# A change to a kernel

A Trainium2 kernel in Tile for eight cores. Each change is traced through the code before it is run; then its result is given, and at the end why.

## The inputs

The reference program's inputs, by name, type and shape, before any split over the cores:

~~~text
x: bfloat16 [10000, 128]
adj: bfloat16 [10000, 10000]
L0_gnn_item_feat: bfloat16 [10000, 128]
L0_gnn_W_item: bfloat16 [128, 128]
L0_gnn_b_item: bfloat16 [128]
L0_gnn_W_user: bfloat16 [128, 128]
L0_gnn_b_user: bfloat16 [128]
L0_ffn_Wr: bfloat16 [128, 8]
L0_ffn_br: bfloat16 [8]
L0_ffn_ln_g: bfloat16 [8, 128]
L0_ffn_ln_b: bfloat16 [8, 128]
L0_ffn_W1: bfloat16 [8, 128, 512]
L0_ffn_b1: bfloat16 [8, 512]
L0_ffn_W2: bfloat16 [8, 512, 128]
L0_ffn_b2: bfloat16 [8, 128]
~~~

## The kernel

This version passes the check below.

~~~python
import concourse.bass as bass
from concourse import mybir
from concourse.masks import make_identity
BF = mybir.dt.bfloat16
F32 = mybir.dt.float32
U32 = mybir.dt.uint32
ACTF = mybir.ActivationFunctionType
OP = mybir.AluOpType
ET = mybir.EngineType
ALL = ("core_a", "core_b", "hbm")
NR = 1250
NRAW = 3
NAT = 2
P = 125
NCH = 10
NB = 39
GW = NB * 64
REM = 4 * GW
D = 128
E = 8
H = 512
EPS = 1e-5
def input_shard_spec():
    return {"x": (ALL, None), "adj": (ALL, None)}
def kernel(tc, ins, outs):
    nc = tc.nc
    x, adj, item = ins["x"], ins["adj"], ins["L0_gnn_item_feat"]
    w_item, b_item = ins["L0_gnn_W_item"], ins["L0_gnn_b_item"]
    w_user, b_user = ins["L0_gnn_W_user"], ins["L0_gnn_b_user"]
    wr, br = ins["L0_ffn_Wr"], ins["L0_ffn_br"]
    ln_g, ln_b = ins["L0_ffn_ln_g"], ins["L0_ffn_ln_b"]
    w1, b1, w2, b2 = ins["L0_ffn_W1"], ins["L0_ffn_b1"], ins["L0_ffn_W2"], ins["L0_ffn_b2"]
    out = outs[0]
    adj_v = adj[:, :].rearrange("(p c) j -> p c j", c=NCH)
    with (
        tc.sbuf_pool(name="const", bufs=1) as cp,
        tc.sbuf_pool(name="work", bufs=3) as wp,
        tc.sbuf_pool(name="small", bufs=2) as sp,
        tc.psum_pool(name="zp", bufs=2) as zp,
        tc.psum_pool(name="hp", bufs=2) as hp,
        tc.psum_pool(name="yp", bufs=2) as yp,
        tc.psum_pool(name="mp", bufs=2) as mp,
        tc.manual_schedule(engines={ET.PE, ET.Activation, ET.DVE, ET.SP, ET.Pool}),
    ):
        raws = [cp.tile([128, 4, GW], BF, name=f"raw{i}") for i in range(NRAW)]
        ats = [cp.tile([128, NB, 128, 2], BF, name=f"at{i}") for i in range(NAT)]
        for i in range(NRAW):
            (nc.vector if i < 2 else nc.gpsimd).memset(raws[i][:, 3, :], 0.0)
        itm = cp.tile([128, NB, 258], BF, name="itm")
        nc.gpsimd.memset(itm[:, :, 0:1], 1.0)
        nc.gpsimd.memset(itm[:, :, 257:258], 1.0)
        ident = cp.tile([128, 128], BF, name="ident")
        make_identity(nc, ident[:])
        def load_item(b0, b1):
            for g in range(4):
                nc.sync.dma_start(
                    out=itm[32 * g : 32 * g + 32, b0:b1, 1:257],
                    in_=item[g * GW + 64 * b0 : g * GW + 64 * b1, :].rearrange("(b r q) d -> r b (q d)", r=32, q=2),
                )
        def load(c, b0=0, b1=NB):
            r = raws[c % NRAW]
            for g in range(4):
                s = adj_v[:, c, g * GW + 64 * b0 : g * GW + 64 * b1]
                nc.sync.dma_start(
                    out=r[32 * g : 32 * g + 32, 0:3, 64 * b0 : 64 * b1], in_=s[0:96].rearrange("(t u) j -> u t j", u=32)
                )
                nc.sync.dma_start(out=r[32 * g : 32 * g + 29, 3, 64 * b0 : 64 * b1], in_=s[96:125])
        def transp(c, t, b0=0, b1=NB):
            v = ats[c % NAT][:].bitcast(F32).rearrange("p b u o -> p b (u o)")
            nc.vector.transpose(
                v[:, b0:b1, 32 * t : 32 * t + 32], raws[c % NRAW][:, t, 64 * b0 : 64 * b1].bitcast(F32)
            )
        xs = cp.tile([P, NCH, D], BF, name="xs")
        nc.scalar.dma_start(out=xs[:], in_=x[:, :].rearrange("(p c) d -> p c d", c=NCH))
        wi_n = cp.tile([128, 128], BF, name="wi_n")
        nc.scalar.dma_start(out=wi_n[:], in_=w_item[:, :])
        wu_n = cp.tile([128, 128], BF, name="wu_n")
        nc.scalar.dma_start(out=wu_n[:], in_=w_user[:, :])
        arem = cp.tile([P, NCH, 16], BF, name="arem")
        nc.scalar.dma_start(out=arem[:], in_=adj_v[:, :, REM : REM + 16])
        itr = cp.tile([16, 130], BF, name="itr")
        nc.gpsimd.memset(itr[:, 0:1], 1.0)
        nc.gpsimd.memset(itr[:, 129:130], 0.0)
        nc.scalar.dma_start(out=itr[:, 1:129], in_=item[REM : REM + 16, :])
        bi_bc = cp.tile([128, D], BF, name="bi_bc")
        nc.scalar.dma_start(out=bi_bc[:], in_=b_item[:].partition_broadcast(128))
        bu_bc = cp.tile([128, D], BF, name="bu_bc")
        nc.scalar.dma_start(out=bu_bc[:], in_=b_user[:].partition_broadcast(128))
        br_bc = cp.tile([128, E], BF, name="br_bc")
        nc.scalar.dma_start(out=br_bc[:], in_=br[:].partition_broadcast(128))
        wr_s = cp.tile([128, E], BF, name="wr_s")
        nc.scalar.dma_start(out=wr_s[:], in_=wr[:, :])
        b2_s = cp.tile([E, D], BF, name="b2_s")
        nc.scalar.dma_start(out=b2_s[:], in_=b2[:, :])
        lng_n = cp.tile([E, D], BF, name="lng_n")
        nc.scalar.dma_start(out=lng_n[:], in_=ln_g[:, :])
        lnb_n = cp.tile([E, D], BF, name="lnb_n")
        nc.scalar.dma_start(out=lnb_n[:], in_=ln_b[:, :])
        b1_t = cp.tile([128, E, 4], BF, name="b1_t")
        nc.scalar.dma_start(out=b1_t[:], in_=b1[:, :].rearrange("e (p c) -> p e c", c=4))
        HB = 20
        load_item(0, HB)
        load(0, 0, HB)
        load_item(HB, NB)
        load(0, HB, NB)
        w1_s = cp.tile([128, E, H], BF, name="w1_s")
        nc.sync.dma_start(out=w1_s[:], in_=w1[:, :, :].rearrange("e d h -> d e h"))
        w2_s = cp.tile([128, E, 4, D], BF, name="w2_s")
        nc.sync.dma_start(out=w2_s[:], in_=w2[:, :, :].rearrange("e (p c) d -> p e c d", c=4))
        for c in range(1, NRAW):
            load(c)
        iota8 = cp.tile([128, E], F32, name="iota8")
        nc.gpsimd.iota(iota8[:], [[1, E]], base=0, channel_multiplier=0, allow_small_or_imprecise_dtypes=True)
        mhalf = cp.tile([128, NCH], F32, name="mhalf")
        nc.gpsimd.memset(mhalf[:], -0.5)
        def mtile(shape, dt):
            return mp.tile(shape, dt, name="m")
        wiT = cp.tile([128, 128], BF, name="wiT")
        wuT = cp.tile([128, 128], BF, name="wuT")
        lngT = cp.tile([128, E], F32, name="lngT")
        lnbT = cp.tile([128, E], BF, name="lnbT")
        for dst, src, k in ((wiT, wi_n, 128), (wuT, wu_n, 128), (lngT, lng_n, E), (lnbT, lnb_n, E)):
            ps = mtile([128, 128], BF)
            nc.tensor.transpose(ps[:, :k], src[:], ident[:k, :k])
            nc.scalar.copy(dst[:], ps[:, :k])
        aremT = cp.tile([16, NCH, 128], BF, name="aremT")
        for c0 in (0, 5):
            ps = mtile([16, 5, 128], BF)
            for c in range(5):
                nc.tensor.transpose(ps[:, c, :P], arem[:, c0 + c, :], ident[:P, :P])
            nc.scalar.copy(aremT[:, c0 : c0 + 5, :P], ps[:, :, :P])
        st0 = cp.tile([P, NCH, 6], F32, name="st0")
        mv0 = cp.tile([P, NCH, 2], F32, name="mv0")
        for c in range(NCH):
            nc.vector.bn_stats(st0[:, c, :], xs[:, c, :])
        for c in range(NCH):
            nc.vector.bn_aggr(mv0[:, c, :], st0[:, c, :])
        r0 = cp.tile([P, NCH], F32, name="r0")
        nc.gpsimd.tensor_scalar(out=r0[:], in0=mv0[:, :, 1], scalar1=EPS, scalar2=None, op0=OP.add)
        nc.gpsimd.tensor_tensor(out=r0[:], in0=r0[:], in1=mhalf[:P, :], op=OP.pow)
        for t in range(4):
            transp(0, t, 0, HB)
        ub = cp.tile([P, NCH, D], F32, name="ub")
        def user_part(c):
            xf = sp.tile([P, D], F32, name="xf")
            nc.gpsimd.tensor_scalar(
                out=xf[:], in0=xs[:, c, :], scalar1=mv0[:, c, 0:1], scalar2=r0[:, c : c + 1],
                op0=OP.subtract, op1=OP.mult,
            )
            hl = sp.tile([P, 2, D], BF, name="hl0")
            nc.gpsimd.tensor_copy(hl[:, 0, :], xf[:])
            nc.gpsimd.tensor_tensor(out=hl[:, 1, :], in0=xf[:], in1=hl[:, 0, :], op=OP.subtract)
            ps = mtile([128, 2, 128], BF)
            for i in range(2):
                nc.tensor.transpose(ps[:, i, :P], hl[:, i, :], ident[:P, :P])
            xT = sp.tile([128, 2, P], BF, name="xT0")
            nc.scalar.copy(xT[:], ps[:, :, :P])
            pu = mtile([P, D], F32)
            for i in range(2):
                nc.tensor.matmul(pu[:], xT[:, i, :], wuT[:], start=(i == 0), stop=(i == 1))
            nc.vector.tensor_tensor(out=ub[:, c, :], in0=pu[:], in1=bu_bc[:P, :], op=OP.add)
        w1p = cp.tile([128, E, 4, 128], BF, name="w1p")
        b1p = cp.tile([128, E * 4], F32, name="b1p")
        def prep_w1(e):
            wv = w1_s[:, e, :].rearrange("d (p c) -> d c p", c=4)
            nc.gpsimd.tensor_scalar(
                out=w1p[:, e, :, :], in0=wv, scalar1=lngT[:, e : e + 1], scalar2=None, op0=OP.mult
            )
        def prep_b1():
            pb = mtile([128, E * 4], F32)
            for e in range(E):
                wv = w1_s[:, e, :].rearrange("d (p c) -> d c p", c=4)
                for k in range(4):
                    nc.tensor.matmul(pb[:, 4 * e + k : 4 * e + k + 1], wv[:, k, :], lnbT[:, e : e + 1], start=True, stop=True)
            nc.vector.tensor_tensor(out=b1p[:], in0=pb[:], in1=b1_t[:].rearrange("p e c -> p (e c)"), op=OP.add)
        zs = [None] * NCH
        def agg_gen(c):
            z = zp.tile([P, 130], F32, name="z")
            zs[c] = z
            at = ats[c % NAT]
            nc.tensor.matmul(z[:, :], aremT[:, c, :P], itr[:], start=True, stop=False)
            for b in range(NB):
                nc.tensor.matmul(z[:, 0:129], at[:, b, 0:P, 0], itm[:, b, 0:129], start=False, stop=False)
                yield
                nc.tensor.matmul(z[:, 1:130], at[:, b, 0:P, 1], itm[:, b, 129:258], start=False, stop=(b == NB - 1))
                yield
        def take(g, n):
            if g is None:
                return
            for _ in range(n):
                if next(g, 0) == 0:
                    return
        outb = cp.tile([128, NCH, D], BF, name="outb")
        S = [dict() for _ in range(NCH)]
        def post0(c):
            s, z = S[c], zs[c]
            hl = s["hl"] = sp.tile([P, 2, D], BF, name="hl")
            nc.scalar.copy(hl[:, 0, :], z[:, 1:129])
            rs = sp.tile([P, 1], F32, name="rs")
            nc.vector.tensor_scalar(out=rs[:], in0=z[:, 0:1], scalar1=z[:, 129:130], scalar2=None, op0=OP.add)
            nc.vector.tensor_tensor(out=hl[:, 1, :], in0=z[:, 1:129], in1=hl[:, 0, :], op=OP.subtract)
            t0 = s["t0"] = sp.tile([P, D], F32, name="t0")
            nc.gpsimd.tensor_scalar(out=t0[:], in0=bi_bc[:P, :], scalar1=rs[:], scalar2=None, op0=OP.mult)
            nc.gpsimd.tensor_tensor(out=t0[:], in0=t0[:], in1=ub[:, c, :], op=OP.add)
        def post1(c):
            s = S[c]
            ps = mtile([128, 2, 128], BF)
            for i in range(2):
                nc.tensor.transpose(ps[:, i, :P], s["hl"][:, i, :], ident[:P, :P])
            zT = s["zT"] = sp.tile([128, 2, P], BF, name="zT")
            nc.scalar.copy(zT[:], ps[:, :, :P])
        def post2(c):
            s = S[c]
            pre = mtile([P, D], F32)
            for i in range(2):
                nc.tensor.matmul(pre[:], s["zT"][:, i, :], wiT[:], start=(i == 0), stop=(i == 1))
            t = sp.tile([P, D], F32, name="t")
            nc.vector.tensor_tensor(out=t[:], in0=pre[:], in1=s["t0"][:], op=OP.add)
            x1 = s["x1"] = sp.tile([P, D], F32, name="x1", bufs=3)
            nc.vector.scalar_tensor_tensor(out=x1[:], in0=t[:], scalar=0.0, in1=xs[:, c, :], op0=OP.max, op1=OP.add)
            st = sp.tile([P, 6], F32, name="st")
            nc.vector.bn_stats(st[:], x1[:])
            mv = sp.tile([P, 2], F32, name="mv")
            nc.vector.bn_aggr(mv[:], st[:])
            q = sp.tile([P, 2], F32, name="q")
            nc.gpsimd.tensor_scalar(out=q[:, 0:1], in0=mv[:, 1:2], scalar1=EPS, scalar2=None, op0=OP.add)
            nc.gpsimd.tensor_scalar(out=q[:, 1:2], in0=mv[:, 1:2], scalar1=1.0 + EPS, scalar2=EPS * EPS, op0=OP.mult, op1=OP.add)
            r = sp.tile([P, 2], F32, name="r")
            nc.gpsimd.tensor_tensor(out=r[:], in0=q[:], in1=mhalf[:P, 0:2], op=OP.pow)
            xf = sp.tile([P, D], F32, name="xf1")
            nc.vector.tensor_scalar(
                out=xf[:], in0=x1[:], scalar1=mv[:, 0:1], scalar2=r[:, 1:2], op0=OP.subtract, op1=OP.mult
            )
            ir = s["ir"] = sp.tile([P, 1], F32, name="ir")
            nc.gpsimd.tensor_scalar(out=ir[:], in0=q[:, 1:2], scalar1=r[:, 1:2], scalar2=r[:, 0:1], op0=OP.mult, op1=OP.mult)
            xh = s["xh"] = sp.tile([P, 2, D], BF, name="xh")
            nc.scalar.copy(xh[:, 0, :], xf[:])
            nc.gpsimd.tensor_tensor(out=xh[:, 1, :], in0=xf[:], in1=xh[:, 0, :], op=OP.subtract)
        def post3(c):
            s = S[c]
            ps = mtile([128, 2, 128], BF)
            for i in range(2):
                nc.tensor.transpose(ps[:, i, :P], s["xh"][:, i, :], ident[:P, :P])
            xT = s["xT"] = sp.tile([128, 2, P], BF, name="xT")
            nc.scalar.copy(xT[:], ps[:, :, :P])
        def post4(c):
            s = S[c]
            lg = mtile([P, E], F32)
            for i in range(2):
                nc.tensor.matmul(lg[:], s["xT"][:, i, :], wr_s[:], start=(i == 0), stop=(i == 1))
            l = sp.tile([P, E], F32, name="l")
            nc.vector.scalar_tensor_tensor(out=l[:], in0=lg[:], scalar=s["ir"][:], in1=br_bc[:P, :], op0=OP.mult, op1=OP.add)
            m8 = sp.tile([P, E], F32, name="m8")
            i8 = sp.tile([P, E], U32, name="i8")
            nc.vector.max(m8[:], l[:])
            nc.vector.max_index(i8[:], m8[:], l[:])
            dd = sp.tile([P, 1], F32, name="dd")
            nc.gpsimd.tensor_tensor(out=dd[:], in0=m8[:, 0:1], in1=m8[:, 1:2], op=OP.subtract)
            th = sp.tile([P, 1], F32, name="th")
            nc.scalar.activation(th[:], dd[:], ACTF.Tanh, scale=0.5)
            idf = sp.tile([P, 2], F32, name="idf")
            nc.gpsimd.tensor_copy(idf[:], i8[:, 0:2])
            wa = sp.tile([P, 2], F32, name="wa")
            nc.gpsimd.tensor_scalar(out=wa[:, 0:1], in0=th[:], scalar1=0.5, scalar2=0.5, op0=OP.mult, op1=OP.add)
            nc.gpsimd.tensor_scalar(out=wa[:, 1:2], in0=th[:], scalar1=-0.5, scalar2=0.5, op0=OP.mult, op1=OP.add)
            o = sp.tile([P, 2, E], F32, name="o")
            for i in range(2):
                nc.gpsimd.tensor_scalar(
                    out=o[:, i, :], in0=iota8[:P, :], scalar1=idf[:, i : i + 1], scalar2=wa[:, i : i + 1], op0=OP.is_equal, op1=OP.mult
                )
            w = s["w"] = sp.tile([P, E], F32, name="w", bufs=3)
            nc.gpsimd.tensor_tensor(out=w[:], in0=o[:, 0, :], in1=o[:, 1, :], op=OP.add)
            wb = s["wb"] = sp.tile([P, E], BF, name="wb")
            nc.gpsimd.tensor_copy(wb[:], w[:])
        def post5(c):
            s = S[c]
            ps = mtile([E, 128], BF)
            nc.tensor.transpose(ps[:, :P], s["wb"][:], ident[:P, :P])
            wT = s["wT"] = sp.tile([E, P], BF, name="wT")
            nc.scalar.copy(wT[:], ps[:, :P])
        def post6(c):
            s = S[c]
            pb2 = mtile([P, D], F32)
            nc.tensor.matmul(pb2[:], s["wT"][:], b2_s[:], start=True, stop=True)
            acc = s["acc"] = sp.tile([P, D], F32, name="acc", bufs=3)
            nc.vector.tensor_tensor(out=acc[:], in0=pb2[:], in1=s["x1"][:], op=OP.add)
        def mm1(c, e):
            s = S[c]
            h = hp.tile([128, 4, P], F32, name="h")
            hT = s["hT", e] = wp.tile([128, 4, P], BF, name="hT")
            for k in range(4):
                nc.tensor.matmul(h[:, k, :], w1p[:, e, k, :], s["xT"][:, 0, :], start=True, stop=True)
            if c >= NCH - 2 and e % 2 == 0:
                hb = wp.tile([128, 4, P], F32, name="hb", bufs=2)
                nc.vector.tensor_tensor(
                    out=hb[:], in0=h[:], in1=b1p[:, 4 * e : 4 * e + 4].unsqueeze(2).broadcast_to([128, 4, P]), op=OP.add
                )
                nc.scalar.activation(hT[:], hb[:], ACTF.Gelu)
            else:
                for k in range(4):
                    nc.scalar.activation(hT[:, k, :], h[:, k, :], ACTF.Gelu, bias=b1p[:, 4 * e + k : 4 * e + k + 1])
        def mm2(c, e):
            s = S[c]
            y = yp.tile([P, D], F32, name="y")
            for k in range(4):
                nc.tensor.matmul(y[:], s["hT", e][:, k, :], w2_s[:, e, k, :], start=(k == 0), stop=(k == 3))
            dst = outb[:P, c, :] if e == E - 1 else s["acc"][:]
            nc.vector.scalar_tensor_tensor(
                out=dst, in0=y[:], scalar=s["w"][:, e : e + 1], in1=s["acc"][:], op0=OP.mult, op1=OP.add
            )
        user_part(0)
        g0 = agg_gen(0)
        take(g0, 2 * HB)
        for t in range(4):
            transp(0, t, HB, NB)
        load(NRAW)
        for c in range(1, 4):
            user_part(c)
        take(g0, 99)
        post0(0)
        for t in range(4):
            transp(1, t)
        load(NRAW + 1)
        post1(0)
        post2(0)
        post3(0)
        post4(0)
        prep_b1()
        for e in range(E):
            prep_w1(e)
        g1 = agg_gen(1)
        take(g1, 99)
        post5(0)
        post6(0)
        for c in range(4, NCH):
            user_part(c)
        for t in range(4):
            transp(2, t)
        load(NRAW + 2)
        for c in range(NCH):
            g = agg_gen(c + 2) if c + 2 < NCH else None
            n = c + 1 if c + 1 < NCH else None
            tr = c + 3 if c + 3 < NCH else None
            for e in range(E + 1):
                if e < E:
                    mm1(c, e)
                if n is not None and e == 0:
                    post0(n)
                take(g, 9)
                if e >= 1:
                    mm2(c, e - 1)
                if n is not None and e in (1, 2, 4, 5, 7, 8):
                    {1: post1, 2: post2, 4: post3, 5: post4, 7: post5, 8: post6}[e](n)
                if tr is not None and e in (1, 3, 5, 7):
                    transp(tr, e // 2)
                    if e == 7 and tr + NRAW < NCH:
                        load(tr + NRAW)
                take(g, 9)
            take(g, 99)
        every = cp.tile([128, 8, NCH, D], BF, name="every")
        with tc.collective(replica_groups=[list(range(8))], shared_outs=[every[:]], sems=1) as cc:
            (recv,) = cc.sems
            inc = cc.remote_dma_broadcast_einops(every[:P], outb[:P], remote_sem=recv, repeat="R p c d -> S p R c d")
            cc.wait_inc(recv, inc, acquire=[every[:]])
        nc.sync.dma_start(out=out[:, :].rearrange("(r p c) d -> p r c d", r=8, c=NCH), in_=every[:P])
~~~

## The check

Each version is built for the chip and then run in the instruction-level simulator with its race detector on. The run must end, and the outputs must be finite and agree with the reference within bounds. A version can fail by a data race, a semaphore race, a deadlock, NaN or inf, wrong values, a read of memory that it has not written, or a refusal by the build. The simulator fills memory that was never written with NaN and refuses most reads of bytes that still belong to an earlier tile. Tile gives a tile its slot at its first write; tiles of one tag take their slots in the order in which the code first writes them, while other ready work may be reordered; a deadlock over slots is found when the kernel is built.

## Change 1, to the kernel above

~~~diff
--- before.py
+++ after.py
@@ -37,9 +37,9 @@
         tc.sbuf_pool(name="work", bufs=3) as wp,
         tc.sbuf_pool(name="small", bufs=2) as sp,
         tc.psum_pool(name="zp", bufs=2) as zp,
-        tc.psum_pool(name="hp", bufs=2) as hp,
+        tc.psum_pool(name="hp", bufs=3) as hp,
         tc.psum_pool(name="yp", bufs=2) as yp,
-        tc.psum_pool(name="mp", bufs=2) as mp,
+        tc.psum_pool(name="mp", bufs=1) as mp,
         tc.manual_schedule(engines={ET.PE, ET.Activation, ET.DVE, ET.SP, ET.Pool}),
     ):
         raws = [cp.tile([128, 4, GW], BF, name=f"raw{i}") for i in range(NRAW)]
@@ -143,19 +143,19 @@
         ub = cp.tile([P, NCH, D], F32, name="ub")
         def user_part(c):
             xf = sp.tile([P, D], F32, name="xf")
-            nc.gpsimd.tensor_scalar(
+            nc.vector.tensor_scalar(
                 out=xf[:], in0=xs[:, c, :], scalar1=mv0[:, c, 0:1], scalar2=r0[:, c : c + 1],
                 op0=OP.subtract, op1=OP.mult,
             )
             hl = sp.tile([P, 2, D], BF, name="hl0")
-            nc.gpsimd.tensor_copy(hl[:, 0, :], xf[:])
+            nc.scalar.copy(hl[:, 0, :], xf[:])
             nc.gpsimd.tensor_tensor(out=hl[:, 1, :], in0=xf[:], in1=hl[:, 0, :], op=OP.subtract)
             ps = mtile([128, 2, 128], BF)
             for i in range(2):
                 nc.tensor.transpose(ps[:, i, :P], hl[:, i, :], ident[:P, :P])
             xT = sp.tile([128, 2, P], BF, name="xT0")
             nc.scalar.copy(xT[:], ps[:, :, :P])
-            pu = mtile([P, D], F32)
+            pu = yp.tile([P, D], F32, name="y")
             for i in range(2):
                 nc.tensor.matmul(pu[:], xT[:, i, :], wuT[:], start=(i == 0), stop=(i == 1))
             nc.vector.tensor_tensor(out=ub[:, c, :], in0=pu[:], in1=bu_bc[:P, :], op=OP.add)
@@ -163,9 +163,13 @@
         b1p = cp.tile([128, E * 4], F32, name="b1p")
         def prep_w1(e):
             wv = w1_s[:, e, :].rearrange("d (p c) -> d c p", c=4)
-            nc.gpsimd.tensor_scalar(
-                out=w1p[:, e, :, :], in0=wv, scalar1=lngT[:, e : e + 1], scalar2=None, op0=OP.mult
-            )
+            dst, g = w1p[:, e, :, :], lngT[:, e : e + 1]
+            if e in (2, 6):
+                nc.gpsimd.tensor_scalar(out=dst, in0=wv, scalar1=g, scalar2=None, op0=OP.mult)
+            elif e % 2 == 0:
+                nc.vector.tensor_scalar(out=dst, in0=wv, scalar1=g, scalar2=None, op0=OP.mult)
+            else:
+                nc.scalar.activation(dst, wv, ACTF.Copy, scale=g)
         def prep_b1():
             pb = mtile([128, E * 4], F32)
             for e in range(E):
@@ -192,24 +196,26 @@
                     return
         outb = cp.tile([128, NCH, D], BF, name="outb")
         S = [dict() for _ in range(NCH)]
-        def post0(c):
+        def s0(c):
             s, z = S[c], zs[c]
+            zf = sp.tile([P, 130], F32, name="zf")
             hl = s["hl"] = sp.tile([P, 2, D], BF, name="hl")
+            nc.scalar.copy(zf[:], z[:, :])
             nc.scalar.copy(hl[:, 0, :], z[:, 1:129])
+            nc.gpsimd.tensor_tensor(out=hl[:, 1, :], in0=zf[:, 1:129], in1=hl[:, 0, :], op=OP.subtract)
             rs = sp.tile([P, 1], F32, name="rs")
-            nc.vector.tensor_scalar(out=rs[:], in0=z[:, 0:1], scalar1=z[:, 129:130], scalar2=None, op0=OP.add)
-            nc.vector.tensor_tensor(out=hl[:, 1, :], in0=z[:, 1:129], in1=hl[:, 0, :], op=OP.subtract)
+            nc.gpsimd.tensor_tensor(out=rs[:], in0=zf[:, 0:1], in1=zf[:, 129:130], op=OP.add)
             t0 = s["t0"] = sp.tile([P, D], F32, name="t0")
             nc.gpsimd.tensor_scalar(out=t0[:], in0=bi_bc[:P, :], scalar1=rs[:], scalar2=None, op0=OP.mult)
             nc.gpsimd.tensor_tensor(out=t0[:], in0=t0[:], in1=ub[:, c, :], op=OP.add)
-        def post1(c):
+        def s1(c):
             s = S[c]
             ps = mtile([128, 2, 128], BF)
             for i in range(2):
                 nc.tensor.transpose(ps[:, i, :P], s["hl"][:, i, :], ident[:P, :P])
             zT = s["zT"] = sp.tile([128, 2, P], BF, name="zT")
             nc.scalar.copy(zT[:], ps[:, :, :P])
-        def post2(c):
+        def s2(c):
             s = S[c]
             pre = mtile([P, D], F32)
             for i in range(2):
@@ -220,30 +226,33 @@
             nc.vector.scalar_tensor_tensor(out=x1[:], in0=t[:], scalar=0.0, in1=xs[:, c, :], op0=OP.max, op1=OP.add)
             st = sp.tile([P, 6], F32, name="st")
             nc.vector.bn_stats(st[:], x1[:])
-            mv = sp.tile([P, 2], F32, name="mv")
+            mv = s["mv"] = sp.tile([P, 2], F32, name="mv")
             nc.vector.bn_aggr(mv[:], st[:])
             q = sp.tile([P, 2], F32, name="q")
             nc.gpsimd.tensor_scalar(out=q[:, 0:1], in0=mv[:, 1:2], scalar1=EPS, scalar2=None, op0=OP.add)
             nc.gpsimd.tensor_scalar(out=q[:, 1:2], in0=mv[:, 1:2], scalar1=1.0 + EPS, scalar2=EPS * EPS, op0=OP.mult, op1=OP.add)
-            r = sp.tile([P, 2], F32, name="r")
+            r = s["r"] = sp.tile([P, 2], F32, name="r")
             nc.gpsimd.tensor_tensor(out=r[:], in0=q[:], in1=mhalf[:P, 0:2], op=OP.pow)
-            xf = sp.tile([P, D], F32, name="xf1")
-            nc.vector.tensor_scalar(
-                out=xf[:], in0=x1[:], scalar1=mv[:, 0:1], scalar2=r[:, 1:2], op0=OP.subtract, op1=OP.mult
-            )
+            nb = s["nb"] = sp.tile([P, 1], F32, name="nb")
+            nc.gpsimd.tensor_scalar(out=nb[:], in0=mv[:, 0:1], scalar1=r[:, 1:2], scalar2=-1.0, op0=OP.mult, op1=OP.mult)
             ir = s["ir"] = sp.tile([P, 1], F32, name="ir")
             nc.gpsimd.tensor_scalar(out=ir[:], in0=q[:, 1:2], scalar1=r[:, 1:2], scalar2=r[:, 0:1], op0=OP.mult, op1=OP.mult)
+            xf = s["xf"] = sp.tile([P, D], F32, name="xf1")
+            nc.gpsimd.tensor_scalar(
+                out=xf[:], in0=x1[:], scalar1=r[:, 1:2], scalar2=nb[:], op0=OP.mult, op1=OP.add
+            )
+        def s3(c):
+            s = S[c]
             xh = s["xh"] = sp.tile([P, 2, D], BF, name="xh")
-            nc.scalar.copy(xh[:, 0, :], xf[:])
-            nc.gpsimd.tensor_tensor(out=xh[:, 1, :], in0=xf[:], in1=xh[:, 0, :], op=OP.subtract)
-        def post3(c):
+            nc.scalar.activation(xh[:, 0, :], s["x1"][:], ACTF.Identity, bias=s["nb"][:], scale=s["r"][:, 1:2])
+            nc.gpsimd.tensor_tensor(out=xh[:, 1, :], in0=s["xf"][:], in1=xh[:, 0, :], op=OP.subtract)
+        def s4(c):
             s = S[c]
             ps = mtile([128, 2, 128], BF)
             for i in range(2):
                 nc.tensor.transpose(ps[:, i, :P], s["xh"][:, i, :], ident[:P, :P])
-            xT = s["xT"] = sp.tile([128, 2, P], BF, name="xT")
-            nc.scalar.copy(xT[:], ps[:, :, :P])
-        def post4(c):
+            nc.scalar.copy(s["xT"][:], ps[:, :, :P])
+        def s5(c):
             s = S[c]
             lg = mtile([P, E], F32)
             for i in range(2):
@@ -251,15 +260,17 @@
             l = sp.tile([P, E], F32, name="l")
             nc.vector.scalar_tensor_tensor(out=l[:], in0=lg[:], scalar=s["ir"][:], in1=br_bc[:P, :], op0=OP.mult, op1=OP.add)
             m8 = sp.tile([P, E], F32, name="m8")
-            i8 = sp.tile([P, E], U32, name="i8")
+            i8 = s["i8"] = sp.tile([P, E], U32, name="i8")
             nc.vector.max(m8[:], l[:])
             nc.vector.max_index(i8[:], m8[:], l[:])
-            dd = sp.tile([P, 1], F32, name="dd")
+            dd = s["dd"] = sp.tile([P, 1], F32, name="dd")
             nc.gpsimd.tensor_tensor(out=dd[:], in0=m8[:, 0:1], in1=m8[:, 1:2], op=OP.subtract)
+        def s6(c):
+            s = S[c]
             th = sp.tile([P, 1], F32, name="th")
-            nc.scalar.activation(th[:], dd[:], ACTF.Tanh, scale=0.5)
+            nc.scalar.activation(th[:], s["dd"][:], ACTF.Tanh, scale=0.5)
             idf = sp.tile([P, 2], F32, name="idf")
-            nc.gpsimd.tensor_copy(idf[:], i8[:, 0:2])
+            nc.gpsimd.tensor_copy(idf[:], s["i8"][:, 0:2])
             wa = sp.tile([P, 2], F32, name="wa")
             nc.gpsimd.tensor_scalar(out=wa[:, 0:1], in0=th[:], scalar1=0.5, scalar2=0.5, op0=OP.mult, op1=OP.add)
             nc.gpsimd.tensor_scalar(out=wa[:, 1:2], in0=th[:], scalar1=-0.5, scalar2=0.5, op0=OP.mult, op1=OP.add)
@@ -272,91 +283,165 @@
             nc.gpsimd.tensor_tensor(out=w[:], in0=o[:, 0, :], in1=o[:, 1, :], op=OP.add)
             wb = s["wb"] = sp.tile([P, E], BF, name="wb")
             nc.gpsimd.tensor_copy(wb[:], w[:])
-        def post5(c):
+        def s7(c):
             s = S[c]
             ps = mtile([E, 128], BF)
             nc.tensor.transpose(ps[:, :P], s["wb"][:], ident[:P, :P])
             wT = s["wT"] = sp.tile([E, P], BF, name="wT")
             nc.scalar.copy(wT[:], ps[:, :P])
-        def post6(c):
+        def s8(c):
             s = S[c]
             pb2 = mtile([P, D], F32)
             nc.tensor.matmul(pb2[:], s["wT"][:], b2_s[:], start=True, stop=True)
+            pbs = sp.tile([P, D], F32, name="pbs")
+            nc.scalar.copy(pbs[:], pb2[:])
             acc = s["acc"] = sp.tile([P, D], F32, name="acc", bufs=3)
-            nc.vector.tensor_tensor(out=acc[:], in0=pb2[:], in1=s["x1"][:], op=OP.add)
-        def mm1(c, e):
-            s = S[c]
-            h = hp.tile([128, 4, P], F32, name="h")
-            hT = s["hT", e] = wp.tile([128, 4, P], BF, name="hT")
-            for k in range(4):
-                nc.tensor.matmul(h[:, k, :], w1p[:, e, k, :], s["xT"][:, 0, :], start=True, stop=True)
-            if c >= NCH - 2 and e % 2 == 0:
-                hb = wp.tile([128, 4, P], F32, name="hb", bufs=2)
-                nc.vector.tensor_tensor(
-                    out=hb[:], in0=h[:], in1=b1p[:, 4 * e : 4 * e + 4].unsqueeze(2).broadcast_to([128, 4, P]), op=OP.add
+            nc.gpsimd.tensor_tensor(out=acc[:], in0=pbs[:], in1=s["x1"][:], op=OP.add)
+        def alloc_xT(cs):
+            n = len(cs)
+            t = sp.tile([128, 2, n, P], BF, name="xT", bufs=3)
+            for i, c in enumerate(cs):
+                S[c]["xT"], S[c]["xTg"] = t[:, :, i, :], t
+        def mm1(cs, e):
+            n = len(cs)
+            s = S[cs[0]]
+            hT = s["hT", e] = wp.tile([128, 4, n, P], BF, name="hT", bufs=4)
+            nk = 4 // n
+            for k0 in range(0, 4, nk):
+                h = hp.tile([128, nk, n * P], F32, name="h")
+                for k in range(nk):
+                    nc.tensor.matmul(h[:, k, :], w1p[:, e, k0 + k, :], s["xTg"][:, 0].rearrange("d n p -> d (n p)"), start=True, stop=True)
+                hv = hT[:, k0 : k0 + nk].rearrange("q k n p -> q k (n p)")
+                b = b1p[:, 4 * e + k0 : 4 * e + k0 + nk]
+                if cs[0] == NCH - 1 and e % 2 == 0:
+                    hb = wp.tile([128, nk, n * P], F32, name="hb", bufs=2)
+                    nc.vector.tensor_tensor(out=hb[:], in0=h[:], in1=b.unsqueeze(2).broadcast_to([128, nk, n * P]), op=OP.add)
+                    nc.scalar.activation(hv, hb[:], ACTF.Gelu)
+                else:
+                    for k in range(nk):
+                        nc.scalar.activation(hv[:, k, :], h[:, k, :], ACTF.Gelu, bias=b[:, k : k + 1])
+        def mm2(cs, e):
+            n = len(cs)
+            s = S[cs[0]]
+            y = yp.tile([P, n, D], F32, name="y")
+            for i in range(n):
+                for k in range(4):
+                    nc.tensor.matmul(y[:, i, :], s["hT", e][:, k, i, :], w2_s[:, e, k, :], start=(k == 0), stop=(k == 3))
+            for i, c in enumerate(cs):
+                acc = S[c]["acc"]
+                nc.vector.scalar_tensor_tensor(
+                    out=outb[:P, c, :] if e == E - 1 else acc[:], in0=y[:, i, :], scalar=S[c]["w"][:, e : e + 1], in1=acc[:],
+                    op0=OP.mult, op1=OP.add,
                 )
-                nc.scalar.activation(hT[:], hb[:], ACTF.Gelu)
-            else:
-                for k in range(4):
-                    nc.scalar.activation(hT[:, k, :], h[:, k, :], ACTF.Gelu, bias=b1p[:, 4 * e + k : 4 * e + k + 1])
-        def mm2(c, e):
-            s = S[c]
-            y = yp.tile([P, D], F32, name="y")
-            for k in range(4):
-                nc.tensor.matmul(y[:], s["hT", e][:, k, :], w2_s[:, e, k, :], start=(k == 0), stop=(k == 3))
-            dst = outb[:P, c, :] if e == E - 1 else s["acc"][:]
-            nc.vector.scalar_tensor_tensor(
-                out=dst, in0=y[:], scalar=s["w"][:, e : e + 1], in1=s["acc"][:], op0=OP.mult, op1=OP.add
-            )
+        def tr(c, t):
+            if c < NCH:
+                transp(c, t)
+                if t == 3 and c + NRAW < NCH:
+                    load(c + NRAW)
+        def step(cs, aggs, per_slot, sched, trs, lag=2):
+            gens = [agg_gen(a) for a in aggs]
+            def agg(n):
+                while n > 0 and gens:
+                    if next(gens[0], 1) is None:
+                        n -= 1
+                    else:
+                        gens.pop(0)
+            trs = list(trs)
+            for e in range(E + lag):
+                for f, c in sched.get((e, "a"), ()):
+                    f(c)
+                if e < E:
+                    mm1(cs, e)
+                for f, c in sched.get((e, "b"), ()):
+                    f(c)
+                agg(per_slot // 2)
+                for f, c in sched.get((e, "c"), ()):
+                    f(c)
+                if e >= lag:
+                    mm2(cs, e - lag)
+                for _ in range(2 if e < 2 and len(cs) == 1 else 1):
+                    if trs:
+                        tr(*trs.pop(0))
+                agg(per_slot - per_slot // 2)
+                for f, c in sched.get((e, "d"), ()):
+                    f(c)
+            for t in trs:
+                tr(*t)
+            agg(999)
+        def run(g, n=999):
+            while n > 0:
+                if next(g, 1) is not None:
+                    return
+                n -= 1
         user_part(0)
+        user_part(1)
         g0 = agg_gen(0)
-        take(g0, 2 * HB)
+        run(g0, 2 * HB)
         for t in range(4):
             transp(0, t, HB, NB)
         load(NRAW)
-        for c in range(1, 4):
+        for c in range(2, 4):
             user_part(c)
-        take(g0, 99)
-        post0(0)
-        for t in range(4):
-            transp(1, t)
-        load(NRAW + 1)
-        post1(0)
-        post2(0)
-        post3(0)
-        post4(0)
+        run(g0)
+        alloc_xT([0])
+        s0(0)
+        s1(0)
+        s2(0)
+        s3(0)
+        s4(0)
         prep_b1()
         for e in range(E):
             prep_w1(e)
-        g1 = agg_gen(1)
-        take(g1, 99)
-        post5(0)
-        post6(0)
+        s5(0)
+        s6(0)
+        s7(0)
+        s8(0)
         for c in range(4, NCH):
             user_part(c)
         for t in range(4):
-            transp(2, t)
-        load(NRAW + 2)
-        for c in range(NCH):
-            g = agg_gen(c + 2) if c + 2 < NCH else None
-            n = c + 1 if c + 1 < NCH else None
-            tr = c + 3 if c + 3 < NCH else None
-            for e in range(E + 1):
-                if e < E:
-                    mm1(c, e)
-                if n is not None and e == 0:
-                    post0(n)
-                take(g, 9)
-                if e >= 1:
-                    mm2(c, e - 1)
-                if n is not None and e in (1, 2, 4, 5, 7, 8):
-                    {1: post1, 2: post2, 4: post3, 5: post4, 7: post5, 8: post6}[e](n)
-                if tr is not None and e in (1, 3, 5, 7):
-                    transp(tr, e // 2)
-                    if e == 7 and tr + NRAW < NCH:
-                        load(tr + NRAW)
-                take(g, 9)
-            take(g, 99)
+            tr(1, t)
+        step([0], [1], 10, {}, [(2, t) for t in range(4)], lag=1)
+        alloc_xT([1, 2])
+        g2 = agg_gen(2)
+        s0(1)
+        run(g2, 15)
+        s1(1)
+        run(g2, 15)
+        s2(1)
+        for t in range(4):
+            tr(3, t)
+        run(g2, 15)
+        s3(1)
+        run(g2, 15)
+        s4(1)
+        run(g2)
+        s5(1)
+        s0(2)
+        s1(2)
+        s6(1)
+        s2(2)
+        s3(2)
+        s7(1)
+        s8(1)
+        s4(2)
+        carry = 2
+        for j in range(4):
+            cs = [2 * j + 1, 2 * j + 2]
+            A, B = 2 * j + 3, 2 * j + 4
+            aggs = [c for c in (A, B) if c < NCH]
+            sched = {(0, "b"): [(s5, carry)], (1, "b"): [(s6, carry)], (1, "d"): [(s7, carry)], (2, "a"): [(s8, carry)]}
+            def add(key, f, c):
+                sched.setdefault(key, []).append((f, c))
+            alloc_xT(aggs)
+            for key, f in (((3, "b"), s0), ((3, "d"), s1), ((4, "d"), s2), ((5, "c"), s3), ((6, "a"), s4), ((6, "c"), s5), ((7, "b"), s6), ((7, "d"), s7), ((8, "b"), s8)):
+                add(key, f, A)
+            if B < NCH:
+                for key, f in (((6, "b"), s0), ((6, "d"), s1), ((7, "c"), s2), ((8, "c"), s3), ((9, "d"), s4)):
+                    add(key, f, B)
+            carry = B
+            trs = [(c, t) for c in (2 * j + 4, 2 * j + 5) for t in range(4)]
+            step(cs, aggs, 28, sched, trs)
+        step([9], [], 0, {}, [], lag=1)
         every = cp.tile([128, 8, NCH, D], BF, name="every")
         with tc.collective(replica_groups=[list(range(8))], shared_outs=[every[:]], sems=1) as cc:
             (recv,) = cc.sems
~~~

### Trace

1. The hunks, in order.
 - Pools: `hp` goes from 2 to 3 slots, `mp` from 2 to 1.
 - `user_part`: `xf` moves to Vector, the high half to Scalar, and `pu` to `yp` tag `y`.
 - `prep_w1` is split over Pool, Vector and Scalar.
 - `post0`..`post6` become `s0`..`s8`, with new tiles `zf`, `nb`, `pbs`; `mv`, `r`, `xf`, `dd`, `i8` are kept in `S`.
 - `alloc_xT`: `xT` becomes `[128, 2, n, P]`, 3 slots.
 - `mm1`/`mm2` take pairs: `hT` is `[128, 4, n, P]` with 4 slots, `h` `[128, nk, n*P]`, `y` `[P, n, D]`.
 - `tr`, `step` and `run` replace the chunk loop with a schedule over pairs.

2. PSUM. `zp` 2, `hp` 3, `yp` 2, `mp` 1 make 8 banks, which is all of them. For n=2, `nk = 4 // n` is 2, so `h` is 2*250*4 = 2000 bytes; for n=1 it is 4*125*4 = 2000. `y` is 2*128*4 = 1024. Each fits one 2 KiB bank, and a matmul's 250 columns stay below 512. This fits.

3. Does `mp` with one slot stall? Each `mtile` is written by PE and drained in the same function: `nc.scalar.copy(zT[:], ps[:, :, :P])`, the `l` operation for `lg`, `nc.scalar.copy(pbs[:], pb2[:])`. In `user_part`, `ps` is drained into `xT0` before `pu`, which now uses `yp`. No function holds two, so no cycle arises.

4. Operands. Pool may not read PSUM. `s0` reads `z` only by `nc.scalar.copy(zf[:], z[:, :])` and the `hl` copy; Pool reads `zf`. In `s8` Pool reads `pbs`. In `s2`/`s3` Pool reads SBUF tiles. Scalar takes `[P,1]` scale and bias as pointer operands, as the Trainium skill allows. `xf` = x1*r + nb with nb = -mean*r equals the old normalisation, and `xh` uses the same expression. This is sound.

5. SBUF growth must be added up. Per partition, bytes, const pool:
 - `raw` 3*19968 = 59904, `at` 2*19968 = 39936, `itm` 20124: 119964.
 - `ident` 256, `xs` 2560, `wi_n`+`wu_n` 512, `arem` 320, `itr` 260: 123872.
 - `bi_bc`+`bu_bc` 512, `br_bc`+`wr_s` 32, `b2_s` 256, `lng_n`+`lnb_n` 512, `b1_t` 64: 125248.
 - `w1_s`+`w2_s` 16384, `iota8` 32, `mhalf` 40, `wiT`+`wuT` 512, `lngT`+`lnbT` 48: 142264.
 - `aremT` 2560, `st0` 240, `mv0` 80, `r0` 40, `ub` 5120: 150304.
 - `w1p` 8192, `b1p` 128, `outb` 2560, `every` 20480: 181664.

6. Work pool: `hT` is 4*2*125*2 = 2000 bytes in 4 slots, 8000 (before: 1000*3 = 3000). `hb` is 2000*2 = 4000. Running total 193664.

7. Small pool, all slots:
 - `xf` 1024, `hl0` 1024, `xT0` 1000, `zf` 1040, `hl` 1024, `rs` 8, `t0` 1024, `zT` 1000, `t` 1024, `x1` 1536: 9704, plus the 1000 correction checked below.
 - `st` 48, `mv`, `q`, `r` 48, `nb`, `ir` 16: 112. `xf1` 1024, `xh` 1024, `xT` 1000*3 = 3000.
 - `l`, `m8`, `i8` 192, `dd`, `th` 16, `idf`, `wa` 32, `o` 128, `w` 96, `wb` 32: 496. `wT` 500, `pbs` 1024, `acc` 1536: 3060.

8. Correction to step 7: the first line adds as 1024+1024 = 2048, 3048, 4088, 5112, 5120, 6144, 7144, 8168, 9704. So it is 9704 and no further 1000 belongs to it. The pool is 9704+112+2048+3000+496+3060 = 18420, and the raw total is 193664+18420 = 212084.

9. The limit: the Trainium skill's SBUF page gives 224 KiB less 16 KiB of descriptor scratch, about 208 KiB, or 212992. Raw, 908 bytes remain. Slots are padded to 32 bytes per partition.
 - Const padding: `itm` 4, `itr` 28, `br_bc`, `wr_s`, `lnbT` 48, `mhalf` 24, `st0` 16, `mv0` 16, `r0` 24: 160.
 - Work: `hT` 64, `hb` 32: 96.
 - Small: `xT0` 24, `zf` 48, `rs` 56, `zT` 24, `st` 16, `mv`, `q`, `r` 144, `nb`, `ir` 112, `xT` 72, `dd`, `th` 112, `idf`, `wa` 96, `wb` 32, `wT` 12: 748.
 
 Padding is 1004, so 213088 against 212992: 96 bytes over. The page says "≈208", so this is a borderline refusal, not a certain one.

10. Slots by program order. `acc`, `w` and `x1` have 3: `s8(3)` at (8,"b") takes `acc(0)`; `s6(4)` takes `w(1)`, last read by `mm2([1,2], 7)` at e=9. `hT(e)` takes `hT(e-4)`, read at e-2. `xT` for [5,6] takes [0]'s. These reuses wait only on earlier code.

11. Are aggregates complete before `s0`? `agg_gen` yields 78 times. With `per_slot` 28, e=0..2 give 84, and `s0(A)` is at (3,"b"). B has 6 by then and 90 after e=5; `s0(B)` is at (6,"b"). Both complete.

12. Are the transposes complete before the aggregates read them? At j=0, `trs` is (4,0)..(4,3),(5,0).., and `2 if e < 2 and len(cs) == 1 else 1` gives one per e. So `transp(4, 3)` comes at e=3. The agg count is 70 after the first half of e=2; the second half's 14 finish chunk 3's 78 and take 6 from `agg_gen(4)`. At e=3, `agg(per_slot // 2)` takes 14 more before `tr(*trs.pop(0))`. Thus 20 matmuls, b=0..9, read `at[:, b, 0:P, ...]` before `transp(4, 3)` writes columns 96..127.

13. What do they read? `ats[0]` holds chunk 2, whose `transp(2, 3)` wrote those columns. They are written bytes of the same tile `at0`, so neither NaN nor a refused read follows. Tile orders the later transpose after those reads, so no race follows either. Users 96..124 of chunk 4 sum chunk 2's adjacency over blocks 0..9, about a quarter of the items. At j=1 and j=2 the same falls on chunks 6 and 8. The results are finite and wrong on every schedule.

14. The other orders hold: `transp(5, 0)` at e=4 follows the end of agg 3, and `transp(4, 0)` follows `run(g2)`. In `step([0], ...)` chunk 2's pieces precede `g2`.

15. Weighing: the stale columns are certain from the printed counts. The space overrun is 96 bytes against an approximate limit; if the build holds to it, refusal comes first. The certain fault ranks higher: wrong values are forecast, with refusal for space the main alternative.

Verdict before the run: it gives wrong values (chance of passing: 3 in 100).

### Result

The version was refused by the build.

~~~text
ValueError: Not enough space for pool "small" with 18.71875 kb per partition, max_allocated=0 in MemoryType.SB. There was 18.46875 kb per partition left
Pool allocated at kernel.py:46
~~~

## Trying a fix

Step 9 found it: its 19168 bytes for pool `small` are the message's 18.71875 kb. Only 18.46875 kb, 18912 bytes, were left, so the overrun is 256 bytes, not 96. One slot of `pbs` supplies 512. Step 12's late `transp(4, 3)` is mended too.

~~~diff
--- before.py
+++ after.py
@@ -294,5 +294,5 @@
             pb2 = mtile([P, D], F32)
             nc.tensor.matmul(pb2[:], s["wT"][:], b2_s[:], start=True, stop=True)
-            pbs = sp.tile([P, D], F32, name="pbs")
+            pbs = sp.tile([P, D], F32, name="pbs", bufs=1)
             nc.scalar.copy(pbs[:], pb2[:])
             acc = s["acc"] = sp.tile([P, D], F32, name="acc", bufs=3)
@@ -360,5 +360,5 @@
                 if e >= lag:
                     mm2(cs, e - lag)
-                for _ in range(2 if e < 2 and len(cs) == 1 else 1):
+                for _ in range(2 if e < 3 - len(cs) else 1):
                     if trs:
                         tr(*trs.pop(0))
~~~

Pool `small` falls to 18656 bytes against 18912. `pbs` is drained within `s8`, so its single slot closes no cycle. For pairs, e=0 now takes two pieces: `transp(4, 3)` comes at e=2 after 70 matmuls, before chunk 4's aggregate begins; `transp(5, 0)` comes at e=3, after chunk 3's 78 end in e=2. Single-chunk steps keep their counts. A further fault hidden behind the space refusal is the remaining risk. Chance of passing: 88 in 100.

The patched version passed the check.

The run confirms that the total now fits and that the patched schedule gives right values; it was not run on a chip. The space fault is cured. The second slot of `pbs` is given up: its next write in `s8` must wait for the Pool addition. A single slot for `zf` would free 544 bytes instead. The new count of transposes was not tested alone, so no run proves that it was needed.

## Why change 1 failed

Each SBUF slot is padded to 32 bytes per partition, and the pools together must fit the space that the build leaves. Here that is 212832 bytes, 160 below the 208 KiB that the Trainium skill's SBUF page gives as approximate.

The change adds 9216 bytes:
- `hT` adds 4992.
- `xT` adds 2048.
- `zf` adds 1088, `pbs` 1024 and `nb` 64.

Before it, 8960 bytes were spare by the same sum.

On a chip. The build refuses this version, so no program exists and nothing reaches a chip.

The trace in hindsight. Step 15 went wrong: "The certain fault ranks higher: wrong values are forecast". A space refusal comes at the build, before any value exists, so it had to rank first. Step 9 had the sum, and its total was already over 212992. It dismissed this as "a borderline refusal, not a certain one". It assumed that "≈208" might leave room upward, but 224 - 16 gives no extra byte. What holds the 160 bytes by which the build's limit is lower is not printed.

Steps 12 and 13 recount correctly: 20 matmuls of `agg_gen(4)` that read `at` precede `transp(4, 3)`. No run showed that second fault by itself. The patched version does not have it: `2 if e < 3 - len(cs) else 1` places the last piece of chunk 4 in e=2, before its aggregate begins, and the first of chunk 5 in e=3, after chunk 3's aggregate is done.

To carry over. When a change adds tiles, slots or wider tiles to nearly full SBUF, sum every pool with 32-byte slot padding, and rank an overshoot of the limit, even a small one, ahead of any fault that needs a running program.
